# A change to a kernel

A Trainium2 kernel in Tile. Each change is traced through the code before it is run; then its result is given, and at the end why.

## The inputs

From the reference program:

~~~python
kernel_name = 'mk_pixart_seq_d1_seqx_r2_67aa4b'
~~~

The reference program's inputs, by name, type and shape:

~~~text
x: float32 [16, 1024, 512]
ctx_1024: float32 [16, 64, 512]
cond_1024: float32 [16, 512]
L0_xcond_Wq: float32 [512, 512]
L0_xcond_bq: float32 [512]
L0_xcond_Wkv: float32 [512, 1024]
L0_xcond_bkv: float32 [1024]
L0_xcond_Wp: float32 [512, 512]
L0_xcond_bp: float32 [512]
L0_xcond_Wss_q: float32 [512, 1024]
L0_xcond_bss_q: float32 [1024]
L0_xcond_Wss_kv: float32 [512, 1024]
L0_xcond_bss_kv: float32 [1024]
~~~

## The kernel

This version passes the check below.

~~~python
import math
from contextlib import ExitStack
import concourse.bass as bass
import concourse.tile as tile
from concourse import mybir
from concourse._compat import with_exitstack
from concourse.masks import make_identity
F32 = mybir.dt.float32
AF = mybir.ActivationFunctionType
ALU = mybir.AluOpType
AX = mybir.AxisListType
PSUM = bass.MemoryType.PSUM
P = 128
EPS = 1e-5
@with_exitstack
def cross_attention_block(
    ctx: ExitStack,
    tc: tile.TileContext,
    x: bass.AP,
    context: bass.AP,
    cond: bass.AP,
    w_q: bass.AP,
    b_q: bass.AP,
    w_kv: bass.AP,
    b_kv: bass.AP,
    w_p: bass.AP,
    b_p: bass.AP,
    w_ss_q: bass.AP,
    b_ss_q: bass.AP,
    w_ss_kv: bass.AP,
    b_ss_kv: bass.AP,
    out: bass.AP,
):
    nc = tc.nc
    B, LQ, H = x.shape
    LKV = context.shape[1]
    NH = 16
    DH = H // NH
    NC = H // P
    HPC = P // DH
    TB = 512
    NT = TB // P
    BPB = LQ // TB
    NB = B * BPB
    NJ = TB // 32
    SCALE = 1.0 / math.sqrt(DH)
    assert H == 512 and 2 * LKV == P and BPB == 2 and NC == 4 and HPC == 4 and B == 16
    const = ctx.enter_context(tc.tile_pool(name="const", bufs=1))
    xpool = ctx.enter_context(tc.tile_pool(name="xpool", bufs=6))
    hpool = ctx.enter_context(tc.tile_pool(name="hpool", bufs=2))
    qpool = ctx.enter_context(tc.tile_pool(name="qpool", bufs=1))
    big = ctx.enter_context(tc.tile_pool(name="big", bufs=4))
    rpool = ctx.enter_context(tc.tile_pool(name="rpool", bufs=2))
    opool = ctx.enter_context(tc.tile_pool(name="opool", bufs=3))
    obpool = ctx.enter_context(tc.tile_pool(name="obpool", bufs=3))
    kvpool = ctx.enter_context(tc.tile_pool(name="kvpool", bufs=1))
    small = ctx.enter_context(tc.tile_pool(name="small", bufs=3))
    ps_s = ctx.enter_context(tc.tile_pool(name="ps_s", bufs=2, space=PSUM))
    ps_m = ctx.enter_context(tc.tile_pool(name="ps_m", bufs=4, space=PSUM))
    ctx.enter_context(tc.manual_schedule())
    def bank(name):
        return ps_m.tile([P, TB], F32, tag="mm", name=name)
    c_sb = const.tile([B, H], F32, name="c_sb")
    nc.sync.dma_start(c_sb, cond)
    NBR = 6 * NC
    brow = const.tile([NBR, P], F32, name="brow")
    at = 0
    for src, n in ((b_ss_q, 2 * NC), (b_ss_kv, 2 * NC), (b_q, NC), (b_kv[0:H], NC)):
        nc.sync.dma_start(brow[at : at + n, :], src.rearrange("(r f) -> r f", f=P))
        at += n
    ctx_tiles, x_tiles = {}, {}
    def load_context(b):
        t = kvpool.tile([P, H], F32, tag="ctx", name=f"ctx_{b}", bufs=2)
        nc.sync.dma_start(t, context[b : b + 2].rearrange("b k h -> (b k) h"))
        ctx_tiles[b] = t
    def load_x(i):
        b, s = divmod(i, BPB)
        t = xpool.tile([P, NT, H], F32, tag="x", name=f"x_{i}")
        nc.sync.dma_start(t, x[b, s * TB : (s + 1) * TB, :].rearrange("(t p) h -> p t h", p=P))
        x_tiles[i] = t
    load_context(0)
    w_ss = {}
    for name, w, eng in (("kv", w_ss_kv, nc.scalar), ("q", w_ss_q, nc.sync)):
        for j in range(2):
            t = big.tile([P, NC, H], F32, tag="big", name=f"wss_{name}_{j}")
            eng.dma_start(t, w[:, j * H : (j + 1) * H].rearrange("(c p) o -> p c o", p=P))
            w_ss[name, j] = t
    load_x(0)
    w_kv_sb = const.tile([P, NC, 2 * H], F32, name="w_kv_sb")
    nc.scalar.dma_start(w_kv_sb, w_kv.rearrange("(c p) o -> p c o", p=P))
    w_q_sb = const.tile([P, NC, H], F32, name="w_q_sb")
    nc.sync.dma_start(w_q_sb, w_q.rearrange("(c p) o -> p c o", p=P))
    load_x(1)
    b_v_sb = const.tile([P, H], F32, name="b_v_sb")
    nc.scalar.dma_start(b_v_sb, b_kv[H : 2 * H].rearrange("(o h) -> o h", o=1).to_broadcast([P, H]))
    b_p_sb = const.tile([P, H], F32, name="b_p_sb")
    nc.scalar.dma_start(b_p_sb, b_p.rearrange("(o h) -> o h", o=1).to_broadcast([P, H]))
    w_p_sb = const.tile([P, NC, H], F32, name="w_p_sb")
    nc.scalar.dma_start(w_p_sb, w_p.rearrange("(c p) o -> p c o", p=P))
    for i in range(2, 5):
        load_x(i)
    ident = const.tile([P, P], F32, name="ident")
    make_identity(nc, ident)
    eps_sb = const.tile([P, 1], F32, name="eps_sb")
    nc.vector.memset(eps_sb, EPS)
    fold = const.tile([P, 2, 32], F32, name="fold")
    nc.vector.memset(fold, 0.0)
    for g in range(4):
        rows = slice(32 * g, 32 * g + 32)
        nc.vector.tensor_copy(fold[rows, g // 2, :], ident[rows, rows])
    pb = bank("pb")
    nc.tensor.transpose(pb[:, :NBR], brow, ident[:NBR, :NBR])
    bias_t = const.tile([P, NBR], F32, name="bias_t")
    nc.vector.tensor_copy(bias_t, pb[:, :NBR])
    bq_t = bias_t[:, 4 * NC : 5 * NC]
    bk_t = bias_t[:, 5 * NC : 6 * NC]
    silu = const.tile([B, H], F32, name="silu")
    nc.scalar.activation(silu, c_sb, AF.Exp, scale=-1.0)
    nc.vector.tensor_scalar_add(silu, silu, 1.0)
    nc.vector.reciprocal(silu, silu)
    nc.vector.tensor_mul(silu, silu, c_sb)
    pc = bank("pc")
    for c in range(NC):
        nc.tensor.transpose(
            pc[:, c * B : (c + 1) * B], silu[:, c * P : (c + 1) * P], ident[:B, :B]
        )
    silu_t = const.tile([P, NC, B], F32, name="silu_t")
    nc.vector.tensor_copy(silu_t.rearrange("p c b -> p (c b)"), pc[:, : NC * B])
    ss = {}
    def scale_shift(name, off):
        W = 2 * P
        pss = bank(f"pss_{name}")
        for c in range(NC):
            for p in range(4):
                nc.tensor.matmul(
                    pss[32 * p : 32 * p + B, :W],
                    lhsT=silu_t[:, c, :],
                    rhs=w_ss[name, p // 2][:, c, (p % 2) * W : (p % 2 + 1) * W],
                    start=(c == 0),
                    stop=(c == NC - 1),
                )
        rows = const.tile([P, W], F32, name=f"ssr_{name}")
        nc.vector.memset(rows, 0.0)
        for p in range(4):
            nc.vector.tensor_copy(rows[32 * p : 32 * p + B, :], pss[32 * p : 32 * p + B, :W])
        pst = bank(f"pst_{name}")
        for s in range(2):
            nc.tensor.transpose(pst[:, s * P : (s + 1) * P], rows[:, s * P : (s + 1) * P], ident)
        t = const.tile([P, 2 * NC, B], F32, name=f"ss_{name}")
        nc.vector.tensor_tensor(
            t.rearrange("f (p s) b -> f s p b", s=2),
            pst[:, : 2 * P].rearrange("f (s p b) -> f s p b", s=2, p=4)[:, :, :, :B],
            bias_t[:, off : off + 2 * NC]
            .rearrange("f (p s) -> f s p", s=2)
            .unsqueeze(3)
            .to_broadcast([P, 2, 4, B]),
            ALU.add,
        )
        nc.vector.tensor_scalar_add(t[:, :NC, :], t[:, :NC, :], 1.0)
        ss[name] = t
    def stats_rows(rows, mv, at):
        for j, r in enumerate(rows):
            bs = small.tile([P, 6], F32, tag="bs", name="bs")
            nc.vector.bn_stats(bs, r)
            nc.vector.bn_aggr(mv[:, at + j, :], bs)
    def rstd_of(mv, n, tag):
        rstd = small.tile([P, 2, n], F32, tag=f"rstd{tag}", name=f"rstd{tag}")
        nc.scalar.activation(rstd[:, 0, :], mv[:, :, 1], AF.Sqrt, bias=eps_sb)
        nc.vector.reciprocal(rstd[:, 0, :], rstd[:, 0, :])
        nc.vector.scalar_tensor_tensor(
            rstd[:, 1, :], mv[:, :, 0], -1.0, rstd[:, 0, :], ALU.mult, ALU.mult
        )
        return rstd
    q_mv, q_rstd, kv_rstd = {}, {}, {}
    def q_stats(i):
        b, s = divmod(i, BPB)
        if s == 0:
            q_mv[b] = small.tile([P, BPB * NT, 2], F32, tag="mvq", name=f"mvq_{b}")
        stats_rows([x_tiles[i][:, t, :] for t in range(NT)], q_mv[b], s * NT)
        if s == BPB - 1:
            q_rstd[b] = rstd_of(q_mv.pop(b), BPB * NT, "q")
    def kv_stats(b):
        mv = small.tile([P, 1, 2], F32, tag="mvk", name=f"mvk_{b}")
        stats_rows([ctx_tiles[b]], mv, 0)
        kv_rstd[b] = rstd_of(mv, 1, "k")
    def normalise(dst, src, rstd, j):
        nc.scalar.activation(
            dst, src, AF.Identity, bias=rstd[:, 1, j : j + 1], scale=rstd[:, 0, j : j + 1]
        )
    h_tiles = {}
    def hidden(i):
        b, s = divmod(i, BPB)
        h = hpool.tile([P, NT, H], F32, tag="h", name=f"h_{i}")
        for t in range(NT):
            normalise(h[:, t, :], x_tiles[i][:, t, :], q_rstd[b], s * NT + t)
            nc.gpsimd.tensor_add(x_tiles[i][:, t, :], x_tiles[i][:, t, :], b_p_sb)
        h_tiles[i] = h
    k_tiles, v_tiles, xk_tiles = {}, {}, {}
    def context_features(b):
        hk = kvpool.tile([P, H], F32, tag="hk", name=f"hk_{b}")
        normalise(hk, ctx_tiles.pop(b), kv_rstd.pop(b), 0)
        pt = bank(f"pkt_{b}")
        for c in range(NC):
            nc.tensor.transpose(pt[:, c * P : (c + 1) * P], hk[:, c * P : (c + 1) * P], ident)
        xk = kvpool.tile([P, NC, P], F32, tag="xk", name=f"xk_{b}")
        sk = ss["kv"]
        for c in range(NC):
            for j in range(2):
                at = c * P + j * LKV
                nc.scalar.activation(
                    xk[:, c, j * LKV : (j + 1) * LKV],
                    pt[:, at : at + LKV],
                    AF.Identity,
                    scale=sk[:, c, b + j : b + j + 1],
                    bias=sk[:, NC + c, b + j : b + j + 1],
                )
        xk_tiles[b] = xk
    def keys(b):
        xk = xk_tiles[b]
        pk = bank(f"pk_{b}")
        for o in range(NC):
            for c in range(NC):
                nc.tensor.matmul(
                    pk[:, o * P : (o + 1) * P],
                    lhsT=w_kv_sb[:, c, o * P : (o + 1) * P],
                    rhs=xk[:, c, :],
                    start=(c == 0),
                    stop=(c == NC - 1),
                )
        kt = kvpool.tile([P, NC, P], F32, tag="kt", name=f"kt_{b}", bufs=2)
        nc.vector.tensor_tensor(
            kt,
            pk.rearrange("p (c k) -> p c k", c=NC),
            bk_t.unsqueeze(2).to_broadcast([P, NC, P]),
            ALU.add,
        )
        for j in range(2):
            k_tiles[b + j] = kt[:, :, j * LKV : (j + 1) * LKV]
    def values(b):
        xk = xk_tiles.pop(b)
        pv = bank(f"pv_{b}")
        for c in range(NC):
            nc.tensor.matmul(
                pv,
                lhsT=xk[:, c, :],
                rhs=w_kv_sb[:, c, H : 2 * H],
                start=(c == 0),
                stop=(c == NC - 1),
            )
        for j in range(2):
            vt = kvpool.tile([P, 2, P], F32, tag="vt", name=f"vt_{b + j}", bufs=4)
            src = slice(j * LKV, (j + 1) * LKV)
            for n in range(2):
                nc.vector.tensor_tensor(
                    vt[n * LKV : (n + 1) * LKV],
                    pv[src].rearrange("p (u n f) -> p n u f", u=2, n=2)[:, n],
                    b_v_sb[src].rearrange("p (u n f) -> p n u f", u=2, n=2)[:, n],
                    ALU.add,
                )
            v_tiles[b + j] = vt
    xt_tiles, qt_tiles = {}, {}
    def features(i):
        b = i // BPB
        h = h_tiles.pop(i)
        sq = ss["q"]
        xt = qpool.tile([P, NC, TB], F32, tag="xt", name=f"xt_{i}")
        for c in range(NC):
            pt = bank(f"pxt_{i}_{c}")
            for t in range(NT):
                nc.tensor.transpose(
                    pt[:, t * P : (t + 1) * P], h[:, t, c * P : (c + 1) * P], ident
                )
            nc.scalar.activation(
                xt[:, c, :],
                pt,
                AF.Identity,
                bias=sq[:, NC + c, b : b + 1],
                scale=sq[:, c, b : b + 1],
            )
        xt_tiles[i] = xt
    def queries(i, o):
        xt = xt_tiles[i]
        if o == 0:
            qt_tiles[i] = qpool.tile([P, NC, TB], F32, tag="qt", name=f"qt_{i}")
        pq = bank(f"pq_{i}_{o}")
        for c in range(NC):
            nc.tensor.matmul(
                pq,
                lhsT=w_q_sb[:, c, o * P : (o + 1) * P],
                rhs=xt[:, c, :],
                start=(c == 0),
                stop=(c == NC - 1),
            )
        nc.scalar.activation(qt_tiles[i][:, o, :], pq, AF.Identity, bias=bq_t[:, o : o + 1])
    halves = {}
    def scores(i, u):
        kt, qt = k_tiles[i // BPB], qt_tiles[i]
        pss = []
        for e in range(2):
            pss.append(ps_s.tile([P, 2, TB], F32, tag="s", name=f"ps_{i}_{u}_{e}"))
        for n in range(2):
            for r in range(HPC):
                rows = slice(32 * r, 32 * r + 32)
                nc.tensor.matmul(
                    pss[r // 2][n * LKV : (n + 1) * LKV, r % 2, :],
                    lhsT=kt[rows, 2 * u + n, :],
                    rhs=qt[rows, 2 * u + n, :],
                    start=True,
                    stop=True,
                )
        m = small.tile([P, HPC, NJ], F32, tag="m", name=f"m_{i}_{u}")
        s_sb = big.tile([P, HPC, TB], F32, tag="big", name=f"s_{i}_{u}")
        for e in range(2):
            nc.vector.tensor_reduce(
                m[:, 2 * e : 2 * e + 2, :],
                pss[e].rearrange("p r (j a) -> p r j a", a=32),
                AX.X,
                ALU.max,
                apply_transpose=True,
            )
        for e in (1, 0):
            nc.scalar.copy(s_sb[:, 2 * e : 2 * e + 2, :], pss[e])
        halves[i, u] = {"m": m, "p": s_sb}
    def shift(i, u):
        d = halves[i, u]
        m, s_sb = d.pop("m"), d["p"]
        other = small.tile([P, HPC, NJ], F32, tag="mo", name=f"mo_{i}_{u}")
        for g in range(4):
            nc.scalar.copy(
                other[32 * (g ^ 1) : 32 * (g ^ 1) + 32], m[32 * g : 32 * g + 32]
            )
        nc.vector.tensor_max(m, m, other)
        mb = big.tile([P, HPC, TB], F32, tag="big", name=f"mb_{i}_{u}")
        nc.vector.transpose(
            mb.rearrange("p r q -> p (r q)"),
            m.rearrange("p r j -> p (r j)").unsqueeze(2).to_broadcast([P, HPC * NJ, 32]),
        )
        nc.gpsimd.tensor_tensor(s_sb, s_sb, mb, ALU.subtract)
    def weights(i, u):
        p = halves[i, u]["p"]
        nc.scalar.activation(p, p, AF.Exp, scale=SCALE)
    def sums(i, u):
        d = halves[i, u]
        l = small.tile([P, HPC, NJ], F32, tag="l", name=f"l_{i}_{u}")
        nc.vector.tensor_reduce(
            l,
            d["p"].rearrange("p r (j a) -> p r j a", a=32),
            AX.X,
            ALU.add,
            apply_transpose=True,
        )
        d["l"] = l
    def inverses(i, u):
        d = halves[i, u]
        l = d.pop("l")
        pl = bank(f"pl_{i}_{u}")
        for n in range(2):
            for r in range(HPC):
                nc.tensor.matmul(
                    pl[32 * r : 32 * r + 32, n * NJ : (n + 1) * NJ],
                    lhsT=fold[:, n, :],
                    rhs=l[:, r, :],
                    start=True,
                    stop=True,
                )
        v = small.tile([P, 2 * NJ], F32, tag="v", name=f"v_{i}_{u}")
        nc.vector.reciprocal(v, pl[:, : 2 * NJ])
        vb = rpool.tile([P, 2, TB], F32, tag="vb", name=f"vb_{i}_{u}")
        nc.vector.transpose(
            vb.rearrange("p n q -> p (n q)"),
            v.unsqueeze(2).to_broadcast([P, 2 * NJ, 32]),
        )
        d["vb"] = vb
    ot_tiles = {}
    def mix(i, u):
        d = halves.pop((i, u))
        p, vb, vt = d["p"], d["vb"], v_tiles[i // BPB]
        po = [bank(f"po_{i}_{u}_{n}") for n in range(2)]
        for r in range(HPC):
            for n in range(2):
                rows = slice(n * LKV, (n + 1) * LKV)
                nc.tensor.matmul(
                    po[n][32 * r : 32 * r + 32, :],
                    lhsT=vt[rows, u, 32 * r : 32 * r + 32],
                    rhs=p[rows, r, :],
                    start=True,
                    stop=True,
                )
        ot = opool.tile([P, 2, TB], F32, tag="ot", name=f"ot_{i}_{u}")
        for n in range(2):
            nc.vector.tensor_mul(ot[:, n, :], po[n], vb[:, n, :])
        ot_tiles[i, u] = ot
    def project(i, t):
        b, s = divmod(i, BPB)
        pp = bank(f"pp_{i}_{t}")
        for c in range(NC):
            nc.tensor.matmul(
                pp,
                lhsT=ot_tiles[i, c // 2][:, c % 2, t * P : (t + 1) * P],
                rhs=w_p_sb[:, c, :],
                start=(c == 0),
                stop=(c == NC - 1),
            )
        ob = obpool.tile([P, H], F32, tag="ob", name=f"ob_{i}_{t}")
        nc.vector.tensor_add(ob, pp, x_tiles[i][:, t, :])
        at_row = s * TB + t * P
        nc.sync.dma_start(out[b, at_row : at_row + P, :], ob)
        if t == NT - 1:
            x_tiles.pop(i)
    scale_shift("kv", 2 * NC)
    kv_stats(0)
    context_features(0)
    scale_shift("q", 0)
    q_stats(0)
    q_stats(1)
    hidden(0)
    features(0)
    keys(0)
    values(0)
    for i in range(NB + 1):
        now, last, nxt = i < NB, i > 0, i + 1 < NB
        if now:
            if i % 4 == 0 and i // 2 + 2 < B:
                load_context(i // 2 + 2)
            queries(i, 0)
        if last:
            sums(i - 1, 1)
            inverses(i - 1, 1)
        if nxt:
            hidden(i + 1)
        if now:
            queries(i, 1)
            scores(i, 0)
        if last:
            mix(i - 1, 1)
        if now:
            shift(i, 0)
            queries(i, 2)
            if i % 2 == 0 and i + 3 < NB:
                q_stats(i + 2)
                q_stats(i + 3)
            queries(i, 3)
            weights(i, 0)
            scores(i, 1)
        if last:
            project(i - 1, 0)
        if now:
            sums(i, 0)
            shift(i, 1)
        if last:
            project(i - 1, 1)
        if nxt:
            features(i + 1)
        if now:
            inverses(i, 0)
            weights(i, 1)
        if last:
            project(i - 1, 2)
        if now and i % 4 == 2 and i // 2 + 1 < B:
            kv_stats(i // 2 + 1)
            context_features(i // 2 + 1)
        if now and i % 4 == 3 and i // 2 + 1 < B:
            keys(i // 2 + 1)
            values(i // 2 + 1)
        if last:
            project(i - 1, 3)
        if now:
            mix(i, 0)
            if i + 5 < NB:
                load_x(i + 5)
_INS = [
    "x",
    "ctx_1024",
    "cond_1024",
    "L0_xcond_Wq",
    "L0_xcond_bq",
    "L0_xcond_Wkv",
    "L0_xcond_bkv",
    "L0_xcond_Wp",
    "L0_xcond_bp",
    "L0_xcond_Wss_q",
    "L0_xcond_bss_q",
    "L0_xcond_Wss_kv",
    "L0_xcond_bss_kv",
]
_OUTS = [((16, 1024, 512), "float32")]
def kernel(**inputs):
    import numpy as _np
    import concourse.bacc as _bacc
    import concourse.tile as _tile
    from concourse import mybir as _mybir
    from concourse.bass_utils import run_bass_kernel_spmd as _run
    nc = _bacc.Bacc("TRN2", target_bir_lowering=False, num_devices=1)
    arrays, args = {}, []
    for name in _INS:
        a = _np.ascontiguousarray(inputs[name])
        arrays[f"in_{name}_dram"] = a
        args.append(nc.dram_tensor(f"in_{name}_dram", a.shape, _mybir.dt.from_np(a.dtype), kind="ExternalInput").ap())
    for i, (shape, dtype) in enumerate(_OUTS):
        dt = _mybir.dt.from_np(_np.dtype(dtype))
        args.append(nc.dram_tensor(f"out_{i}_dram", shape, dt, kind="ExternalOutput").ap())
    with _tile.TileContext(nc) as tc:
        cross_attention_block(tc, *args)
    r = _run(nc, [arrays], core_ids=[0])
    return r.results[0]["out_0_dram"]
~~~

## The check

Each version is built for the chip and then run in the instruction-level simulator with its race detector on. The run must end, and the outputs must be finite and agree with the reference within bounds. A version can fail by a data race, a semaphore race, a deadlock, NaN or inf, wrong values, a read of memory that it has not written, or a refusal by the build. The simulator fills memory that was never written with NaN and refuses most reads of bytes that still belong to an earlier tile. Tile gives a tile its slot at its first write; tiles of one tag take their slots in the order in which the code first writes them, while other ready work may be reordered; a deadlock over slots is found when the kernel is built.

## Change 1, to the kernel above

~~~diff
--- before.py
+++ after.py
@@ -6,6 +6,7 @@
 from concourse._compat import with_exitstack
 from concourse.masks import make_identity
 F32 = mybir.dt.float32
+I32 = mybir.dt.int32
 AF = mybir.ActivationFunctionType
 ALU = mybir.AluOpType
 AX = mybir.AxisListType
@@ -42,16 +43,18 @@
     NT = TB // P
     BPB = LQ // TB
     NB = B * BPB
-    NJ = TB // 32
+    UQ = TB // 2
+    NJ = UQ // 32
+    HK = LKV // 2
     SCALE = 1.0 / math.sqrt(DH)
     assert H == 512 and 2 * LKV == P and BPB == 2 and NC == 4 and HPC == 4 and B == 16
     const = ctx.enter_context(tc.tile_pool(name="const", bufs=1))
     xpool = ctx.enter_context(tc.tile_pool(name="xpool", bufs=6))
-    hpool = ctx.enter_context(tc.tile_pool(name="hpool", bufs=2))
-    qpool = ctx.enter_context(tc.tile_pool(name="qpool", bufs=1))
-    big = ctx.enter_context(tc.tile_pool(name="big", bufs=4))
+    hpool = ctx.enter_context(tc.tile_pool(name="hpool", bufs=1))
+    qpool = ctx.enter_context(tc.tile_pool(name="qpool", bufs=2))
+    big = ctx.enter_context(tc.tile_pool(name="big", bufs=3))
     rpool = ctx.enter_context(tc.tile_pool(name="rpool", bufs=2))
-    opool = ctx.enter_context(tc.tile_pool(name="opool", bufs=3))
+    opool = ctx.enter_context(tc.tile_pool(name="opool", bufs=2))
     obpool = ctx.enter_context(tc.tile_pool(name="obpool", bufs=3))
     kvpool = ctx.enter_context(tc.tile_pool(name="kvpool", bufs=1))
     small = ctx.enter_context(tc.tile_pool(name="small", bufs=3))
@@ -70,7 +73,7 @@
         at += n
     ctx_tiles, x_tiles = {}, {}
     def load_context(b):
-        t = kvpool.tile([P, H], F32, tag="ctx", name=f"ctx_{b}", bufs=2)
+        t = kvpool.tile([P, H], F32, tag="ctx", name=f"ctx_{b}")
         nc.sync.dma_start(t, context[b : b + 2].rearrange("b k h -> (b k) h"))
         ctx_tiles[b] = t
     def load_x(i):
@@ -82,7 +85,8 @@
     w_ss = {}
     for name, w, eng in (("kv", w_ss_kv, nc.scalar), ("q", w_ss_q, nc.sync)):
         for j in range(2):
-            t = big.tile([P, NC, H], F32, tag="big", name=f"wss_{name}_{j}")
+            pool, tag = (big, "big") if name == "kv" else (xpool, "x")
+            t = pool.tile([P, NC, H], F32, tag=tag, name=f"wss_{name}_{j}")
             eng.dma_start(t, w[:, j * H : (j + 1) * H].rearrange("(c p) o -> p c o", p=P))
             w_ss[name, j] = t
     load_x(0)
@@ -91,23 +95,20 @@
     w_q_sb = const.tile([P, NC, H], F32, name="w_q_sb")
     nc.sync.dma_start(w_q_sb, w_q.rearrange("(c p) o -> p c o", p=P))
     load_x(1)
-    b_v_sb = const.tile([P, H], F32, name="b_v_sb")
-    nc.scalar.dma_start(b_v_sb, b_kv[H : 2 * H].rearrange("(o h) -> o h", o=1).to_broadcast([P, H]))
+    b_v_sb = const.tile([P, P], F32, name="b_v_sb")
+    for c in range(NC):
+        nc.scalar.dma_start(
+            b_v_sb[c * 32 : (c + 1) * 32, :],
+            b_kv[H + c * P : H + (c + 1) * P].rearrange("(o h) -> o h", o=1).to_broadcast([32, P]),
+        )
     b_p_sb = const.tile([P, H], F32, name="b_p_sb")
     nc.scalar.dma_start(b_p_sb, b_p.rearrange("(o h) -> o h", o=1).to_broadcast([P, H]))
     w_p_sb = const.tile([P, NC, H], F32, name="w_p_sb")
     nc.scalar.dma_start(w_p_sb, w_p.rearrange("(c p) o -> p c o", p=P))
-    for i in range(2, 5):
+    for i in range(2, 4):
         load_x(i)
     ident = const.tile([P, P], F32, name="ident")
     make_identity(nc, ident)
-    eps_sb = const.tile([P, 1], F32, name="eps_sb")
-    nc.vector.memset(eps_sb, EPS)
-    fold = const.tile([P, 2, 32], F32, name="fold")
-    nc.vector.memset(fold, 0.0)
-    for g in range(4):
-        rows = slice(32 * g, 32 * g + 32)
-        nc.vector.tensor_copy(fold[rows, g // 2, :], ident[rows, rows])
     pb = bank("pb")
     nc.tensor.transpose(pb[:, :NBR], brow, ident[:NBR, :NBR])
     bias_t = const.tile([P, NBR], F32, name="bias_t")
@@ -158,47 +159,60 @@
         )
         nc.vector.tensor_scalar_add(t[:, :NC, :], t[:, :NC, :], 1.0)
         ss[name] = t
-    def stats_rows(rows, mv, at):
+    def stats_rows(rows, tag):
+        mv = small.tile([P, len(rows), 2], F32, tag=f"mv{tag}", name=f"mv{tag}")
         for j, r in enumerate(rows):
             bs = small.tile([P, 6], F32, tag="bs", name="bs")
             nc.vector.bn_stats(bs, r)
-            nc.vector.bn_aggr(mv[:, at + j, :], bs)
+            nc.vector.bn_aggr(mv[:, j, :], bs)
+        return mv
     def rstd_of(mv, n, tag):
         rstd = small.tile([P, 2, n], F32, tag=f"rstd{tag}", name=f"rstd{tag}")
-        nc.scalar.activation(rstd[:, 0, :], mv[:, :, 1], AF.Sqrt, bias=eps_sb)
-        nc.vector.reciprocal(rstd[:, 0, :], rstd[:, 0, :])
+        tmp = small.tile([P, 2, n], F32, tag=f"newton{tag}", name=f"newton{tag}")
+        y, v, t = rstd[:, 0, :], tmp[:, 0, :], tmp[:, 1, :]
+        nc.vector.tensor_scalar_add(v, mv[:, :, 1], EPS)
+        nc.vector.tensor_single_scalar(
+            y.bitcast(I32), v.bitcast(I32), 1, op=ALU.arith_shift_right
+        )
+        nc.vector.tensor_scalar(
+            y.bitcast(I32), y.bitcast(I32), -1, 0x5F3759DF, ALU.mult, ALU.add
+        )
+        for _ in range(3):
+            nc.vector.scalar_tensor_tensor(t, y, -0.5, y, ALU.mult, ALU.mult)
+            nc.vector.tensor_mul(t, t, v)
+            nc.vector.scalar_tensor_tensor(y, t, 1.5, y, ALU.add, ALU.mult)
         nc.vector.scalar_tensor_tensor(
-            rstd[:, 1, :], mv[:, :, 0], -1.0, rstd[:, 0, :], ALU.mult, ALU.mult
+            rstd[:, 1, :], mv[:, :, 0], -1.0, y, ALU.mult, ALU.mult
         )
         return rstd
     q_mv, q_rstd, kv_rstd = {}, {}, {}
     def q_stats(i):
-        b, s = divmod(i, BPB)
-        if s == 0:
-            q_mv[b] = small.tile([P, BPB * NT, 2], F32, tag="mvq", name=f"mvq_{b}")
-        stats_rows([x_tiles[i][:, t, :] for t in range(NT)], q_mv[b], s * NT)
-        if s == BPB - 1:
-            q_rstd[b] = rstd_of(q_mv.pop(b), BPB * NT, "q")
+        q_mv[i] = stats_rows([x_tiles[i][:, t, :] for t in range(NT)], "q")
+    def q_scale(i):
+        q_rstd[i] = rstd_of(q_mv.pop(i), NT, "q")
     def kv_stats(b):
-        mv = small.tile([P, 1, 2], F32, tag="mvk", name=f"mvk_{b}")
-        stats_rows([ctx_tiles[b]], mv, 0)
-        kv_rstd[b] = rstd_of(mv, 1, "k")
+        kv_rstd[b] = rstd_of(stats_rows([ctx_tiles[b]], "k"), 1, "k")
     def normalise(dst, src, rstd, j):
         nc.scalar.activation(
             dst, src, AF.Identity, bias=rstd[:, 1, j : j + 1], scale=rstd[:, 0, j : j + 1]
         )
     h_tiles = {}
     def hidden(i):
-        b, s = divmod(i, BPB)
         h = hpool.tile([P, NT, H], F32, tag="h", name=f"h_{i}")
+        rstd = q_rstd.pop(i)
         for t in range(NT):
-            normalise(h[:, t, :], x_tiles[i][:, t, :], q_rstd[b], s * NT + t)
+            normalise(h[:, t, :], x_tiles[i][:, t, :], rstd, t)
+        h_tiles[i] = h
+    def residual(i):
+        for t in range(NT):
             nc.gpsimd.tensor_add(x_tiles[i][:, t, :], x_tiles[i][:, t, :], b_p_sb)
-        h_tiles[i] = h
-    k_tiles, v_tiles, xk_tiles = {}, {}, {}
-    def context_features(b):
+    k_tiles, v_tiles, xk_tiles, hk_tiles = {}, {}, {}, {}
+    def context_hidden(b):
         hk = kvpool.tile([P, H], F32, tag="hk", name=f"hk_{b}")
         normalise(hk, ctx_tiles.pop(b), kv_rstd.pop(b), 0)
+        hk_tiles[b] = hk
+    def context_features(b):
+        hk = hk_tiles.pop(b)
         pt = bank(f"pkt_{b}")
         for c in range(NC):
             nc.tensor.transpose(pt[:, c * P : (c + 1) * P], hk[:, c * P : (c + 1) * P], ident)
@@ -238,32 +252,31 @@
             k_tiles[b + j] = kt[:, :, j * LKV : (j + 1) * LKV]
     def values(b):
         xk = xk_tiles.pop(b)
-        pv = bank(f"pv_{b}")
-        for c in range(NC):
-            nc.tensor.matmul(
-                pv,
-                lhsT=xk[:, c, :],
-                rhs=w_kv_sb[:, c, H : 2 * H],
-                start=(c == 0),
-                stop=(c == NC - 1),
-            )
+        pv = bank(f"pv_{b}").rearrange("p (j z f) -> p j z f", j=2, z=2)
+        for j in range(2):
+            for z in range(2):
+                at = j * LKV + z * HK
+                for k in range(NC):
+                    for c in range(NC):
+                        nc.tensor.matmul(
+                            pv[c * 32 : (c + 1) * 32, j, z, :],
+                            lhsT=xk[:, k, at : at + HK],
+                            rhs=w_kv_sb[:, k, H + c * P : H + (c + 1) * P],
+                            start=(k == 0),
+                            stop=(k == NC - 1),
+                        )
         for j in range(2):
             vt = kvpool.tile([P, 2, P], F32, tag="vt", name=f"vt_{b + j}", bufs=4)
-            src = slice(j * LKV, (j + 1) * LKV)
-            for n in range(2):
-                nc.vector.tensor_tensor(
-                    vt[n * LKV : (n + 1) * LKV],
-                    pv[src].rearrange("p (u n f) -> p n u f", u=2, n=2)[:, n],
-                    b_v_sb[src].rearrange("p (u n f) -> p n u f", u=2, n=2)[:, n],
-                    ALU.add,
-                )
+            nc.vector.tensor_tensor(
+                vt, pv[:, j], b_v_sb.unsqueeze(1).to_broadcast([P, 2, P]), ALU.add
+            )
             v_tiles[b + j] = vt
     xt_tiles, qt_tiles = {}, {}
     def features(i):
         b = i // BPB
         h = h_tiles.pop(i)
         sq = ss["q"]
-        xt = qpool.tile([P, NC, TB], F32, tag="xt", name=f"xt_{i}")
+        xt = qpool.tile([P, NC, TB], F32, tag="xt", name=f"xt_{i}", bufs=1)
         for c in range(NC):
             pt = bank(f"pxt_{i}_{c}")
             for t in range(NT):
@@ -292,111 +305,98 @@
                 stop=(c == NC - 1),
             )
         nc.scalar.activation(qt_tiles[i][:, o, :], pq, AF.Identity, bias=bq_t[:, o : o + 1])
-    halves = {}
+    units = {}
     def scores(i, u):
         kt, qt = k_tiles[i // BPB], qt_tiles[i]
         pss = []
         for e in range(2):
-            pss.append(ps_s.tile([P, 2, TB], F32, tag="s", name=f"ps_{i}_{u}_{e}"))
-        for n in range(2):
+            t = ps_s.tile([P, 2, TB], F32, tag="s", name=f"ps_{i}_{u}_{e}")
+            pss.append(t.rearrange("p r (z q) -> p r z q", z=2))
+        for z in range(2):
             for r in range(HPC):
                 rows = slice(32 * r, 32 * r + 32)
-                nc.tensor.matmul(
-                    pss[r // 2][n * LKV : (n + 1) * LKV, r % 2, :],
-                    lhsT=kt[rows, 2 * u + n, :],
-                    rhs=qt[rows, 2 * u + n, :],
-                    start=True,
-                    stop=True,
-                )
-        m = small.tile([P, HPC, NJ], F32, tag="m", name=f"m_{i}_{u}")
-        s_sb = big.tile([P, HPC, TB], F32, tag="big", name=f"s_{i}_{u}")
+                for c in range(NC):
+                    nc.tensor.matmul(
+                        pss[r // 2][32 * c : 32 * c + 32, r % 2, z, :],
+                        lhsT=kt[rows, c, z * HK : (z + 1) * HK],
+                        rhs=qt[rows, c, u * UQ : (u + 1) * UQ],
+                        start=True,
+                        stop=True,
+                    )
+        m2 = small.tile([P, HPC, 2, NJ], F32, tag="m2", name=f"m2_{i}_{u}")
+        s_sb = big.tile([P, HPC, 2, UQ], F32, tag="big", name=f"s_{i}_{u}")
         for e in range(2):
+            rs = slice(2 * e, 2 * e + 2)
             nc.vector.tensor_reduce(
-                m[:, 2 * e : 2 * e + 2, :],
-                pss[e].rearrange("p r (j a) -> p r j a", a=32),
+                m2[:, rs].rearrange("p r z j -> p r (z j)"),
+                pss[e].rearrange("p r z (j a) -> p r (z j) a", a=32),
                 AX.X,
                 ALU.max,
                 apply_transpose=True,
             )
-        for e in (1, 0):
-            nc.scalar.copy(s_sb[:, 2 * e : 2 * e + 2, :], pss[e])
-        halves[i, u] = {"m": m, "p": s_sb}
-    def shift(i, u):
-        d = halves[i, u]
-        m, s_sb = d.pop("m"), d["p"]
-        other = small.tile([P, HPC, NJ], F32, tag="mo", name=f"mo_{i}_{u}")
-        for g in range(4):
-            nc.scalar.copy(
-                other[32 * (g ^ 1) : 32 * (g ^ 1) + 32], m[32 * g : 32 * g + 32]
-            )
-        nc.vector.tensor_max(m, m, other)
-        mb = big.tile([P, HPC, TB], F32, tag="big", name=f"mb_{i}_{u}")
+            nc.scalar.copy(s_sb[:, rs], pss[e])
+        m = small.tile([P, HPC, NJ], F32, tag="m", name=f"m_{i}_{u}")
+        nc.vector.tensor_max(m, m2[:, :, 0, :], m2[:, :, 1, :])
+        mb = rpool.tile([P, HPC, UQ], F32, tag="mb", name=f"mb_{i}_{u}")
         nc.vector.transpose(
             mb.rearrange("p r q -> p (r q)"),
             m.rearrange("p r j -> p (r j)").unsqueeze(2).to_broadcast([P, HPC * NJ, 32]),
         )
-        nc.gpsimd.tensor_tensor(s_sb, s_sb, mb, ALU.subtract)
+        nc.gpsimd.tensor_tensor(
+            s_sb, s_sb, mb.unsqueeze(2).to_broadcast([P, HPC, 2, UQ]), ALU.subtract
+        )
+        units[i, u] = s_sb
     def weights(i, u):
-        p = halves[i, u]["p"]
+        p = units[i, u]
         nc.scalar.activation(p, p, AF.Exp, scale=SCALE)
-    def sums(i, u):
-        d = halves[i, u]
-        l = small.tile([P, HPC, NJ], F32, tag="l", name=f"l_{i}_{u}")
+    def divide(i, u):
+        p = units[i, u]
+        l2 = small.tile([P, HPC, 2, NJ], F32, tag="l2", name=f"l2_{i}_{u}")
         nc.vector.tensor_reduce(
-            l,
-            d["p"].rearrange("p r (j a) -> p r j a", a=32),
+            l2.rearrange("p r z j -> p r (z j)"),
+            p.rearrange("p r z (j a) -> p r (z j) a", a=32),
             AX.X,
             ALU.add,
             apply_transpose=True,
         )
-        d["l"] = l
-    def inverses(i, u):
-        d = halves[i, u]
-        l = d.pop("l")
-        pl = bank(f"pl_{i}_{u}")
-        for n in range(2):
-            for r in range(HPC):
-                nc.tensor.matmul(
-                    pl[32 * r : 32 * r + 32, n * NJ : (n + 1) * NJ],
-                    lhsT=fold[:, n, :],
-                    rhs=l[:, r, :],
-                    start=True,
-                    stop=True,
-                )
-        v = small.tile([P, 2 * NJ], F32, tag="v", name=f"v_{i}_{u}")
-        nc.vector.reciprocal(v, pl[:, : 2 * NJ])
-        vb = rpool.tile([P, 2, TB], F32, tag="vb", name=f"vb_{i}_{u}")
+        v = small.tile([P, HPC, NJ], F32, tag="v", name=f"v_{i}_{u}")
+        nc.vector.tensor_add(v, l2[:, :, 0, :], l2[:, :, 1, :])
+        nc.vector.reciprocal(v, v)
+        vb = rpool.tile([P, HPC, UQ], F32, tag="vb", name=f"vb_{i}_{u}")
         nc.vector.transpose(
-            vb.rearrange("p n q -> p (n q)"),
-            v.unsqueeze(2).to_broadcast([P, 2 * NJ, 32]),
-        )
-        d["vb"] = vb
+            vb.rearrange("p r q -> p (r q)"),
+            v.rearrange("p r j -> p (r j)").unsqueeze(2).to_broadcast([P, HPC * NJ, 32]),
+        )
+        nc.gpsimd.tensor_tensor(
+            p, p, vb.unsqueeze(2).to_broadcast([P, HPC, 2, UQ]), ALU.mult
+        )
     ot_tiles = {}
     def mix(i, u):
-        d = halves.pop((i, u))
-        p, vb, vt = d["p"], d["vb"], v_tiles[i // BPB]
-        po = [bank(f"po_{i}_{u}_{n}") for n in range(2)]
-        for r in range(HPC):
-            for n in range(2):
-                rows = slice(n * LKV, (n + 1) * LKV)
-                nc.tensor.matmul(
-                    po[n][32 * r : 32 * r + 32, :],
-                    lhsT=vt[rows, u, 32 * r : 32 * r + 32],
-                    rhs=p[rows, r, :],
-                    start=True,
-                    stop=True,
-                )
-        ot = opool.tile([P, 2, TB], F32, tag="ot", name=f"ot_{i}_{u}")
-        for n in range(2):
-            nc.vector.tensor_mul(ot[:, n, :], po[n], vb[:, n, :])
+        p, vt = units.pop((i, u)), v_tiles[i // BPB]
+        po = [bank(f"po_{i}_{u}_{e}").rearrange("p (c q) -> p c q", c=2) for e in range(2)]
+        for z in range(2):
+            for c in range(NC):
+                rows = slice(32 * c, 32 * c + 32)
+                for r in range(HPC):
+                    nc.tensor.matmul(
+                        po[c // 2][32 * r : 32 * r + 32, c % 2, :],
+                        lhsT=vt[rows, z, 32 * r : 32 * r + 32],
+                        rhs=p[rows, r, z, :],
+                        start=(z == 0),
+                        stop=(z == 1),
+                    )
+        ot = opool.tile([P, NC, UQ], F32, tag="ot", name=f"ot_{i}_{u}")
+        for e in range(2):
+            nc.scalar.copy(ot[:, 2 * e : 2 * e + 2, :], po[e])
         ot_tiles[i, u] = ot
     def project(i, t):
         b, s = divmod(i, BPB)
+        u, w = divmod(t, 2)
         pp = bank(f"pp_{i}_{t}")
         for c in range(NC):
             nc.tensor.matmul(
                 pp,
-                lhsT=ot_tiles[i, c // 2][:, c % 2, t * P : (t + 1) * P],
+                lhsT=ot_tiles[i, u][:, c, w * P : (w + 1) * P],
                 rhs=w_p_sb[:, c, :],
                 start=(c == 0),
                 stop=(c == NC - 1),
@@ -409,65 +409,85 @@
             x_tiles.pop(i)
     scale_shift("kv", 2 * NC)
     kv_stats(0)
+    context_hidden(0)
     context_features(0)
     scale_shift("q", 0)
+    load_x(4)
+    load_x(5)
     q_stats(0)
+    q_scale(0)
+    hidden(0)
+    residual(0)
+    features(0)
     q_stats(1)
-    hidden(0)
-    features(0)
+    q_scale(1)
+    hidden(1)
+    residual(1)
     keys(0)
+    for o in range(NC):
+        queries(0, o)
+    features(1)
     values(0)
+    q_stats(2)
+    q_scale(2)
     for i in range(NB + 1):
-        now, last, nxt = i < NB, i > 0, i + 1 < NB
-        if now:
-            if i % 4 == 0 and i // 2 + 2 < B:
-                load_context(i // 2 + 2)
-            queries(i, 0)
-        if last:
-            sums(i - 1, 1)
-            inverses(i - 1, 1)
+        now, last, nxt, nxt2 = i < NB, i > 0, i + 1 < NB, i + 2 < NB
+        kvb = i // 4 * 2 + 2
+        kv = i % 4 if kvb < B else None
+        if now:
+            scores(i, 0)
         if nxt:
-            hidden(i + 1)
-        if now:
-            queries(i, 1)
-            scores(i, 0)
+            queries(i + 1, 0)
+        if i + 3 < NB:
+            q_stats(i + 3)
+        if nxt:
+            queries(i + 1, 1)
         if last:
             mix(i - 1, 1)
         if now:
-            shift(i, 0)
-            queries(i, 2)
-            if i % 2 == 0 and i + 3 < NB:
-                q_stats(i + 2)
-                q_stats(i + 3)
-            queries(i, 3)
             weights(i, 0)
+        if nxt2:
+            hidden(i + 2)
+        if kv == 0:
+            load_context(kvb)
+        if kv == 1:
+            context_hidden(kvb)
+        if kv == 2:
+            context_features(kvb)
+        if now:
+            divide(i, 0)
+        if last:
+            project(i - 1, 1)
+            project(i - 1, 2)
+        if kv == 3:
+            keys(kvb)
+        if now:
             scores(i, 1)
         if last:
-            project(i - 1, 0)
-        if now:
-            sums(i, 0)
-            shift(i, 1)
-        if last:
-            project(i - 1, 1)
+            project(i - 1, 3)
+        if nxt2:
+            residual(i + 2)
+        if last and i + 5 < NB:
+            load_x(i + 5)
+        if i + 3 < NB:
+            q_scale(i + 3)
+        if kv == 0:
+            kv_stats(kvb)
         if nxt:
-            features(i + 1)
-        if now:
-            inverses(i, 0)
+            queries(i + 1, 2)
+        if now:
             weights(i, 1)
-        if last:
-            project(i - 1, 2)
-        if now and i % 4 == 2 and i // 2 + 1 < B:
-            kv_stats(i // 2 + 1)
-            context_features(i // 2 + 1)
-        if now and i % 4 == 3 and i // 2 + 1 < B:
-            keys(i // 2 + 1)
-            values(i // 2 + 1)
-        if last:
-            project(i - 1, 3)
+        if nxt:
+            queries(i + 1, 3)
         if now:
             mix(i, 0)
-            if i + 5 < NB:
-                load_x(i + 5)
+            divide(i, 1)
+        if nxt2:
+            features(i + 2)
+        if now:
+            project(i, 0)
+        if kv == 3:
+            values(kvb)
 _INS = [
     "x",
     "ctx_1024",
~~~

### Trace

1. Hunks in order.
- `I32` added; `UQ`=256, `NJ`=8, `HK`=32.
- Pools: `hpool` 1, `qpool` 2, `big` 3, `opool` 2; tag `ctx` drops to 1 slot.
- `wss_q_*` move to tag `x`; `b_v_sb` becomes [128,128]; preload is x2, x3; `eps_sb` and `fold` removed.
- Statistics per block; `rstd_of` becomes a Newton iteration on DVE with an int32 seed.
- `hidden`/`residual` and `context_hidden`/`context_features` split.
- `values`: 64 matmuls into one bank viewed [j,z,128].
- `xt` 1 slot.
- `scores`: PSUM viewed [r,z,256]; absorbs `shift`; new tags `m2`, `mb`.
- `divide` replaces `sums`/`inverses`.
- `mix`: `po` viewed [c%2,256], `start=(z == 0)`; `project` reindexed.
- New prologue and loop order.

2. SBUF per partition, KiB. const: `c_sb` 2, `brow` 0.5, `w_kv_sb` 16, `w_q_sb` 8, `b_v_sb` 0.5, `b_p_sb` 2, `w_p_sb` 8, `ident` 0.5, `silu` 2, `silu_t` 0.25, `ssr` 2, `ss` 1, `bias_t` 0.1: about 43. xpool 48, hpool 8, `xt` 8 + `qt` 16, big 24, rpool `mb` 8 + `vb` 8, opool 8, obpool 6, kvpool 2+2+2+4+4=14, small about 3. Total about 194, against about 208 usable. PSUM: `ps_s` 2×2 banks plus `ps_m` 4 is 8, unchanged. Space fits.

3. Tag `x`, 6 slots. First writes: wss_q_0, wss_q_1, x0, x1, x2, x3, which fill all six. `load_x(4)` and `load_x(5)` stand after `scale_shift("q", 0)`, whose matmuls are the last readers of both weight tiles. In the loop, `load_x(i + 5)` follows `project(i - 1, 3)`: at i=1 x6 takes x0's slot, at i=26 x31 takes x25's. `q_stats(i + 3)` reads a tile loaded two trips earlier. No cycle arises.

4. Other slots. `big` (3): after the two `wss_kv` tiles, s(i-1,1) and s(i,0) are live at the top of a trip; `mix(i - 1, 1)` frees one before `scores(i, 1)`. `qt` (2): `queries(i + 1, 0)` needs qt(i-1), last read by `scores(i - 1, 1)` in the trip before. `xt` (1): `features(i + 2)` follows `queries(i + 1, 3)`. `h` (1): `hidden(i + 2)` follows `features(i + 1)` of the earlier trip. `ot` (2): `mix(i - 1, 1)` needs ot(i-2,1), freed by `project(i - 2, 3)`; `mix(i, 0)` needs ot(i-1,0), freed by `project(i - 1, 1)`. `ctx`: loaded at kv==0, released by `context_hidden` at kv==1. `keys(kvb)` runs at i=3 for batch 2, first used at i=4; `values(kvb)` ends trip 3, first used by `mix(4, 0)`. Each release precedes its reuse in program order.

5. Residual order. `q_stats(i + 3)` and `hidden(i + 2)` read x before `residual(i + 2)` adds `b_p_sb`; each block gets one `residual` (0, 1 in the prologue, 2..31 in the loop). The values stay as before.

6. Newton seed. The Trainium skill, "DVE: scalar operands, raw-bit mode, write accounting and state across instructions", states the ALU is fp32 and immediates are fp32. `-1 * y + 0x5F3759DF` near 2^30 rounds by about 128 units of a 23-bit mantissa, a relative seed change near 1e-5; three steps converge from a 3.5% seed. Whether the builder accepts these int32 forms, the Trainium skill does not say.

7. `values`. In each (j,z), k=0 starts four groups, one per quadrant c, and k=1..3 complete them before the next (j,z) starts. A start clears bits of finished groups only, and their data stays. Result: partition c*32+key, free z and feature f of chunk c; `b_v_sb` row block c holds `b_kv[H + c*P :]`. The layout is consistent.

8. `scores`. All matmuls have `start=True, stop=True`. Row tile r writes `pss[r // 2][..., r % 2, z, :]`; index `r % 2` spans 512 fp32, a whole bank, so each row tile has its own bank. The transposed reduce takes the maximum over 32 keys in each quadrant, `tensor_max` joins z=0 and z=1, and `mb` broadcasts back. `divide` mirrors this with sums. All of `pss`, `m2`, `l2` is written before it is read.

9. `mix`, bank placement. `po[c // 2]` is one `bank()` tile of 512 fp32; `c % 2` picks columns 0:256 or 256:512 of that bank. `rows = slice(32 * c, 32 * c + 32)` is the start partition of `lhsT` and `rhs`, which the Trainium skill, "TensorE: Matmul & The Clock Gate", makes the row tile, and row tiles run concurrently. First call `mix(0, 0)`, z=0:
- c=0, row tile 0: r=0..3 write `po[0]` quadrants 0..3, columns 0:256.
- c=1, row tile 32: r=0..3 write `po[0]` quadrants 0..3, columns 256:512.
- c=2, c=3: the same pair on `po[1]`.
Does anything hold c=1 until c=0 has finished? The Trainium skill, "PSUM — Partial Sum Buffer", states that different row tiles may not access one bank at the same time, that software must synchronise them, and that such writes of one tiling mode into one bank × quadrant raise the collision error. The c=0 and c=1 matmuls touch disjoint bytes, sit next to each other on the TensorE queue, and no line places a wait between them. Under Tile two TensorE instructions get queue order only, which does not cover row tiles. The old `mix` gave each row tile n its own `po[n]`; that separation is gone. This is an unordered bank conflict, at the fifth matmul of `mix(0, 0)`.

10. `mix`, accumulation bits. At z=0, c=0 sets the bits of columns 0:256 in quadrant r. Then c=1 with `start=True` clears the bits of the whole bank in that quadrant. At z=1, c=0 with `start=False` finds them clear and overwrites, so chunks 0 and 2 lose keys 0..31; chunks 1 and 3 accumulate properly. On a chip the output would be finite and wrong, but this happens at z=1.

11. `project`. `u, w = divmod(t, 2)`: t=1 reads ot(i,0) columns 128:256, t=2 reads ot(i,1) columns 0:128; `project(i, 0)` follows `mix(i, 0)`. At i=32, `mix(31, 1)` and `project(31, 1..3)` finish the output. All rows are written.

12. Weighing. Space and slots hold, so the build should go through, the int32 forms of step 6 being the open point. Two faults are certain, both in `mix(0, 0)`: the row-tile conflict on one bank at z=0, c=1, and the lost partial sums at z=1. The conflict is met first and during the run. The forecast is a PSUM bank conflict.

Verdict before the run: it fails with a data race (chance of passing: 2 in 100).

### Result

The version failed with a data race.

~~~text
PsumBankConflict: PSUM bank conflict (core 0): PE WRITE(po_0_0_0_697) and the earlier PE WRITE(po_0_0_0_697) both use PSUM bank 7, partitions 0-31, and nothing orders them: the earlier instruction is PE instruction #254 and engine PE is only synchronized with PE instructions through #213. PSUM collision: two Tensor Engine matmuls from different row tiles (stationary operands at SBUF partitions 0 and 32, tiling mode 32x32) write the same PSUM bank quadrant (partitions 0-31 and 0-31) without ordering. The PE array runs different row tiles of one tiling mode concurrently; on trn2 this is NRT error 1004 (PSUM_COLLISION) at 4 or more fp32 columns per matmul and silently wrong sums at 1-2 columns.
Prior Instruction I-699 :  PE Matmult wait:S[Pool_49]>=12 out=[dt.float32@po_0_0_0_697_set:[[512, 32], [1, 256]]] in=[dt.float32@s_0_0_549_set:[[2048, 32], [1, 256]], dt.float32@vt_0_482_set:[[256, 32], [1, 32]]] start_tensor_calc=True stop_tensor_calc=False tile_size=(32, 32) tile_position=(0, 0) 
Current Instruction I-703 :  PE Matmult out=[dt.float32@po_0_0_0_697_set+256:[[512, 32], [1, 256]]] in=[dt.float32@s_0_0_549_set+65536:[[2048, 32], [1, 256]], dt.float32@vt_0_482_set+8192:[[256, 32], [1, 32]]] start_tensor_calc=True stop_tensor_calc=False tile_size=(32, 32) tile_position=(32, 0) 
~~~

## Trying a fix

Step 9 found it: I-699 is `mix(0, 0)` at z=0, c=0, r=0; I-703, at offset 256 and `tile_position=(32, 0)`, is c=1, r=0. The repair must give each c its own bank; that also cures step 10's cleared bits, which a wait alone would leave.

~~~diff
--- before.py
+++ after.py
@@ -374,5 +374,5 @@
     def mix(i, u):
         p, vt = units.pop((i, u)), v_tiles[i // BPB]
-        po = [bank(f"po_{i}_{u}_{e}").rearrange("p (c q) -> p c q", c=2) for e in range(2)]
+        po = [bank(f"po_{i}_{u}_{c}") for c in range(NC)]
         for z in range(2):
             for c in range(NC):
@@ -380,5 +380,5 @@
                 for r in range(HPC):
                     nc.tensor.matmul(
-                        po[c // 2][32 * r : 32 * r + 32, c % 2, :],
+                        po[c][32 * r : 32 * r + 32, :UQ],
                         lhsT=vt[rows, z, 32 * r : 32 * r + 32],
                         rhs=p[rows, r, z, :],
@@ -387,6 +387,6 @@
                     )
         ot = opool.tile([P, NC, UQ], F32, tag="ot", name=f"ot_{i}_{u}")
-        for e in range(2):
-            nc.scalar.copy(ot[:, 2 * e : 2 * e + 2, :], po[e])
+        for c in range(NC):
+            nc.scalar.copy(ot[:, c, :], po[c][:, :UQ])
         ot_tiles[i, u] = ot
     def project(i, t):
~~~

Each row tile c writes only its own bank, and each bank quadrant gets one start at z=0 followed by its addition at z=1. The four `po` tiles take all four `mm` slots at once; earlier users have their readers before `mix` in program order, and PSUM stays at eight banks. The remaining risk is a later fault, in the loop or in the numbers, that the first one hid. A pass is likely. Chance of passing: 88 in 100.

The patched version passed the check.

The run confirms that the build and simulator accept the patched `mix`; it was not run on a chip. The patch cures the fault, and no run tested the bits alone. "The repair must give each c its own bank" is too strong: z inside c, with a wait between c=0 and c=1 and another between c=2 and c=3, would also do. `mix` now holds all four `mm` slots, each half used.

## Why change 1 failed

The Trainium skill, "PSUM — Partial Sum Buffer", gives the rule: different row tiles of one tiling mode run concurrently and may not write one bank × quadrant unless software orders them. The fault is real on a chip: these matmuls are wide enough to raise the collision error. Before the change, each row tile n of `mix` had its own `po[n]`, and each output was one finished group, so no open sum could lose its bits.

The trace in hindsight. Step 9 decided it and holds. Step 10's lost partial sums follow from the code and the zero-region rule; the run stopped earlier, so that fault was not run by itself. Step 6 left open whether the int32 seed builds, and step 12 repeated the doubt; the build went through, which settles that point. The patched version passed with the same `rstd_of`, so the seed's values are borne out in the simulator only. The space total of step 2 and the slot order of steps 3 and 4 were accepted by the build.

To carry over. When a change packs two matmul outputs into different columns of one PSUM bank, compare the start partitions of their operands: different row tiles of one tiling mode writing the same quadrant need either banks of their own or a wait or an explicit drain between them. Check too whether the second `start=True` clears the bits of a group still open in that bank and quadrant.
